# Graph layer: layer norm, edge gather, sorted segment sum, two-layer MLP

A Trainium2 kernel in Tile, and a series of changes to it. Each change is traced through the code, then its result is given.

The kernel normalises node rows, writes them to DRAM as `h_rows`, and keeps a three-part bf16 copy in SBUF as `hp`. Edges, sorted by destination, are taken in groups of `P * G`; the rows of some columns come by indirect DMA and, from group `F0` on, those of the last `H` columns by one-hot matmuls, `slots_of` and then `pick`. `messages` adds the edge attributes and applies Relu into `msg`, `window_sum` multiplies `msg` by a one-hot of window slots into PSUM, and `sum_into_z` adds that window to `z` on VectorE, `LAG` groups behind. Finished blocks of `z` go through `hidden`, `result` and `store`, and edges that did not fit a window or a rank are added at the end under `tc.If`. Slots, releases and tracked accesses of the pooled tiles order the engines; PSUM offers eight banks for the tags `rows`, `half`, `pick` and `agg`.

## The reference

~~~python
import numpy as np
import jax
import jax.numpy as jnp
def _softmax(x, axis=-1):
    return jax.nn.softmax(x, axis=axis)
def _gelu(x):
    return jax.nn.gelu(x, approximate=True)
def _silu(x):
    return jax.nn.silu(x)
def _sigmoid(x):
    return jax.nn.sigmoid(x)
def _layernorm(x, axis=-1, eps=1e-05):
    m = jnp.mean(x, axis=axis, keepdims=True)
    v = jnp.var(x, axis=axis, keepdims=True)
    return (x - m) / jnp.sqrt(v + eps)
def _scatter_add(tgt, idx, src, axis=0):
    return tgt.at[idx].add(src)
def _segment_sum(src, seg, n):
    return jax.ops.segment_sum(src, seg, n)
kernel_name = 'mk_gnn_preln_d1_gnn_r8_fca230'
def setup_inputs(seed: int=0):
    np.random.seed(seed)
    _w = jnp.asarray
    def _rec_inputs():
        import jax
        import jax.numpy as jnp
        _gk = jax.random.key(seed)
        x = -0.000202 + 1 * jax.random.normal(jax.random.fold_in(_gk, 1), (6250, 64), jnp.float32)
        _s = jax.random.randint(jax.random.fold_in(_gk, 2), (100000,), 0, 6250, jnp.int32)
        _d = jax.random.randint(jax.random.fold_in(_gk, 3), (100000,), 0, 6250, jnp.int32)
        _loop = jnp.arange(6250, dtype=jnp.int32)
        src = jnp.concatenate([_s, _d, _loop])
        dst = jnp.concatenate([_d, _s, _loop])
        _o = jnp.argsort(dst, stable=True)
        src = src[_o]
        dst = dst[_o]
        edge_attr_64 = -5.16925e-05 + 1.00005 * jax.random.normal(jax.random.fold_in(_gk, 11), (206250, 64), jnp.float32)
        return (x, src, dst, edge_attr_64)
    x, src, dst, edge_attr_64 = _rec_inputs()
    def _L0_gnn_setup():
        import jax, jax.numpy as jnp
        import numpy as np
        N_NODES = 12500
        N_EDGES = 200000
        D = 64
        key = jax.random.key(seed)
        ks = jax.random.split(key, 7)
        x = jax.random.normal(ks[0], (N_NODES, D), dtype=jnp.float32)
        edge_index = jax.random.randint(ks[1], (2, N_EDGES), 0, N_NODES, dtype=jnp.int64)
        edge_attr = jax.random.normal(ks[2], (N_EDGES, D), dtype=jnp.float32)
        s = 1.0 / np.sqrt(D)
        W1 = jax.random.normal(ks[3], (D, D), dtype=jnp.float32) * s
        b1 = jnp.zeros((D,), dtype=jnp.float32)
        W2 = jax.random.normal(ks[4], (D, D), dtype=jnp.float32) * s
        b2 = jnp.zeros((D,), dtype=jnp.float32)
        return {'x': x, 'edge_index': edge_index, 'edge_attr': edge_attr, 'W1': W1, 'b1': b1, 'W2': W2, 'b2': b2}
    _L0_gnn_all = _L0_gnn_setup()
    _L0_gnn_in = {k: v for k, v in _L0_gnn_all.items() if k in ('W1', 'b1', 'W2', 'b2')}
    del _L0_gnn_all
    return {'x': x, 'src': src, 'dst': dst, 'edge_attr_64': edge_attr_64, 'L0_gnn_W1': _L0_gnn_in['W1'], 'L0_gnn_b1': _L0_gnn_in['b1'], 'L0_gnn_W2': _L0_gnn_in['W2'], 'L0_gnn_b2': _L0_gnn_in['b2']}
def reference(x, src, dst, edge_attr_64, L0_gnn_W1, L0_gnn_b1, L0_gnn_W2, L0_gnn_b2):
    import jax
    import jax.numpy as jnp
    def _L0_gnn_ref(x, edge_index, edge_attr, W1, b1, W2, b2):
        import jax, jax.numpy as jnp
        import numpy as np
        N_NODES = 12500
        N_EDGES = 200000
        D = 64
        src = edge_index[0]
        dst = edge_index[1]
        msg = jax.nn.relu(x[src] + edge_attr)
        agg = jax.ops.segment_sum(msg, dst, num_segments=x.shape[0])
        h = x + agg
        h = jax.nn.relu(h @ W1 + b1)
        return h @ W2 + b2
    edge_index = jnp.stack([src, dst])
    h = jnp.maximum(_layernorm(x, axis=-1), 0.0)
    x = x + _L0_gnn_ref(h, edge_index, edge_attr_64, L0_gnn_W1, L0_gnn_b1, L0_gnn_W2, L0_gnn_b2)
    return x
_drawn_inputs = setup_inputs
def setup_inputs(seed=0):
    import zlib
    import numpy as np
    out = dict(_drawn_inputs(seed))
    spreads = {'L0_gnn_b1': (0.0, 0.8), 'L0_gnn_b2': (0.0, 0.8)}
    factors = {}
    for name, (base, spread) in spreads.items():
        noise = np.random.default_rng([zlib.crc32(name.encode()), seed]).standard_normal(out[name].shape)
        drawn = base * np.exp(spread * noise) if base else spread * noise
        out[name] = jnp.asarray(drawn.astype(out[name].dtype))
    for name, factor in factors.items():
        out[name] = (out[name] * factor).astype(out[name].dtype)
    return out
~~~

## The kernel

This version passes the check below.

~~~python
from contextlib import ExitStack
import concourse.bass as bass
import concourse.tile as tile
from concourse import mybir
from concourse.bass import ds
from concourse.masks import make_identity
from concourse._compat import with_exitstack
F32 = mybir.dt.float32
I32 = mybir.dt.int32
I16 = mybir.dt.int16
BF16 = mybir.dt.bfloat16
F16 = mybir.dt.float16
AF = mybir.ActivationFunctionType
ALU = mybir.AluOpType
AX = mybir.AxisListType
DVE = mybir.EngineType.DVE
N, E, D = 6250, 206250, 64
P = 128
G = 6
GE = P * G
NG = E // GE
TE = E - NG * GE
TP, TG = 71, 6
assert TP * TG == TE
TJ = 3
TD = TJ * P - (TE - P)
C = NG * G
CT = TJ + 1
CP = C + G
W = 32
WB = 512
R = 4
NB = N // (P * R)
TN = N - NB * P * R
EPS = 1e-5
LOOK = 12
AHEAD = 9
LAG = 2
AB = 4
RV = 16
H = 3
PP, RR = 112, 56
NP = PP * RR
assert (PP - 1) * RR < N <= NP
LASTR = N - (PP - 1) * RR
PARTS, BB = 28, 2
assert PARTS * BB == RR
S = 32
Q = PARTS * S // P
XC = 14
RAW = 5
F0 = RAW
KS = (NG + 1 - F0) // 2
assert F0 + 2 * KS == NG + 1
SETS = 3
assert KS % SETS == 0
NCH = KS // SETS
CC = SETS * 2 * H
ROUND = 1.5 * 2 ** 23
BIAS, STEP = 4096, 512
CHECKS = [NG // 4, NG // 2, 3 * NG // 4, NG - 6]
READY = [min(NG, -(-E * P * R * (c + 1) // (N * GE)) + 1) for c in range(NB)]
@with_exitstack
def kernel_body(
    ctx: ExitStack,
    tc: tile.TileContext,
    x: bass.AP,
    src_main: bass.AP,
    src_tail: bass.AP,
    dst_main: bass.AP,
    dst_tail: bass.AP,
    edge_attr: bass.AP,
    w1: bass.AP,
    b1: bass.AP,
    w2: bass.AP,
    b2: bass.AP,
    out: bass.AP,
):
    nc = tc.nc
    ctx.enter_context(tc.manual_schedule())
    const = ctx.enter_context(tc.tile_pool(name="const", bufs=1))
    edge = ctx.enter_context(tc.tile_pool(name="edge", bufs=LOOK))
    work = ctx.enter_context(tc.tile_pool(name="work", bufs=2))
    rank = ctx.enter_context(tc.tile_pool(name="rank", bufs=2))
    dram = ctx.enter_context(tc.tile_pool(name="dram", bufs=1, space=bass.MemoryType.DRAM))
    psum = ctx.enter_context(tc.tile_pool(name="psum", bufs=2, space=bass.MemoryType.PSUM))
    src_sb = const.tile([P, CP], I32, name="src_sb")
    dst_sb = const.tile([P, CP], I32, name="dst_sb")
    FIRST = (F0 + 2 * 2 * SETS) * G
    nc.sync.dma_start(out=src_sb[:, :FIRST], in_=src_main[:, :FIRST])
    ln_stack = ExitStack()
    lnp = ln_stack.enter_context(tc.tile_pool(name="ln", bufs=2))
    x_sb = lnp.tile([PP, RR, D], F32, name="x_sb", bufs=1)
    eps_sb = const.tile([P, 1], F32, name="eps_sb")
    nc.vector.memset(eps_sb, EPS)
    low = PP // 32 * 32
    nc.vector.memset(x_sb[low:PP, LASTR:].rearrange("p r d -> p (r d)"), 0.0)
    for r in range(0, RR, XC):
        nc.sync.dma_start(
            out=x_sb[:PP - 1, r:r + XC].rearrange("p r d -> p (r d)"),
            in_=x[:(PP - 1) * RR, :].rearrange("(p r) d -> p r d", r=RR)[:, r:r + XC].rearrange("p r d -> p (r d)"),
        )
        if r == 0:
            nc.sync.dma_start(out=x_sb[PP - 1:, :LASTR].rearrange("p r d -> p (r d)"),
                              in_=x[(PP - 1) * RR:, :].rearrange("(p r) d -> p (r d)", r=LASTR))
    nc.scalar.dma_start(out=src_sb[:, FIRST:C], in_=src_main[:, FIRST:])
    warm = const.tile([P, 1], F32, name="warm")
    nc.scalar.activation(warm, eps_sb, AF.Sqrt)
    def tail_load(t_sb, tail):
        flat = tail.rearrange("p j -> (p j)")
        nc.scalar.dma_start(out=t_sb[:, CP - CT:CP - 1], in_=flat[:TJ * P].rearrange("(p j) -> p j", j=TJ))
        nc.scalar.dma_start(out=t_sb[:, CP - 1:], in_=flat[TE - P:].rearrange("(p j) -> p j", j=1))
    nc.vector.memset(src_sb[:, C:CP - CT], 0.0)
    nc.vector.memset(dst_sb[:, C:CP - CT], 0.0)
    tail_load(src_sb, src_tail)
    nc.scalar.dma_start(out=dst_sb[:, :C], in_=dst_main)
    tail_load(dst_sb, dst_tail)
    w1_sb = const.tile([P, D], F32, name="w1_sb")
    w2_sb = const.tile([D, D], F32, name="w2_sb")
    b1_sb = const.tile([D, 1], F32, name="b1_sb")
    b2_sb = const.tile([P, D], F32, name="b2_sb")
    ident = lnp.tile([P, P], F32, name="ident", bufs=1)
    make_identity(nc, ident)
    slots = const.tile([P, WB], F32, name="slots")
    nc.gpsimd.iota(slots, pattern=[[1, WB]], base=1, channel_multiplier=0,
                   allow_small_or_imprecise_dtypes=True)
    ones = const.tile([P, P], F32, name="ones")
    nc.vector.memset(ones, 1.0)
    from0 = const.tile([P, S], F32, name="from0")
    nc.gpsimd.iota(from0, pattern=[[1, S]], base=0, channel_multiplier=0, allow_small_or_imprecise_dtypes=True)
    ident_b = const.tile([P, P], BF16, name="ident_b")
    nc.vector.tensor_copy(ident_b, ident)
    ones_b = const.tile([P, P], BF16, name="ones_b")
    nc.vector.memset(ones_b, 1.0)
    upper = const.tile([P, P], BF16, name="upper")
    nc.gpsimd.affine_select(out=upper, in_=ones_b, compare_op=ALU.is_gt, fill=0.0, base=0,
                            pattern=[[1, P]], channel_multiplier=-1)
    ids = const.tile([P, Q], F32, name="ids")
    for j in range(P // S):
        nc.gpsimd.iota(ids[j * S:(j + 1) * S], pattern=[[STEP * (P // S), Q]], base=BIAS + STEP * j,
                       channel_multiplier=1, allow_small_or_imprecise_dtypes=True)
    nodes_of = const.tile([P, BB], F32, name="nodes_of")
    nc.gpsimd.iota(nodes_of, pattern=[[PP, BB]], base=1, channel_multiplier=1, allow_small_or_imprecise_dtypes=True)
    hp = const.tile([PP, RR, 3, D], BF16, name="hp")
    h_rows = dram.tile([NP, D], F32, name="h_rows")
    z = const.tile([P, N + W], F32, name="z")
    nc.vector.memset(z[D:], 0.0)
    nc.vector.memset(z[:D, N:], 0.0)
    def attr_load(ea, g):
        if g < NG:
            nc.sync.dma_start(out=ea.rearrange("p j d -> p (j d)"),
                              in_=edge_attr[g * GE:(g + 1) * GE, :].rearrange("(p j) d -> p (j d)", j=G))
        else:
            nc.sync.dma_start(out=ea[:, G - CT:G - 1].rearrange("p j d -> p (j d)"),
                              in_=edge_attr[C * P:(C + TJ) * P, :].rearrange("(p j) d -> p (j d)", j=TJ))
            nc.sync.dma_start(out=ea[:, G - 1, :], in_=edge_attr[E - P:, :])
    def gather(xg, idx, n, rows):
        for j in range(n):
            nc.gpsimd.indirect_dma_start(
                out=xg[:, j, :], out_offset=None, in_=rows[:, :],
                in_offset=bass.IndirectOffsetOnAxis(ap=idx[:, j:j + 1], axis=0))
    def first_col(g):
        return 0 if g < NG else G - CT
    def pool_cols(g):
        return G - H if g >= F0 else G
    def load(g):
        ea = edge.tile([P, G, D], F32, name="ea")
        attr_load(ea, g)
        lo, hi = first_col(g), pool_cols(g)
        if g < RAW:
            xg = lnp.tile([P, G, D], F32, name="xr", bufs=RAW)
        else:
            xg = edge.tile([P, G - H, D], F32, name="xg")
        gather(xg[:, lo:], src_sb[:, g * G + lo:g * G + hi], hi - lo, x if g < RAW else h_rows)
        return ea, xg
    def cols_of(g):
        return slice(g * G + first_col(g), (g + 1) * G)
    loaded = [load(g) for g in range(RAW)]
    part = const.tile([P, NCH, CC], BF16, name="part")
    node = const.tile([P, NCH, CC], BF16, name="node")
    code = const.tile([P, NCH, CC], F32, name="code")
    of_part = const.tile([P, PARTS], F32, name="of_part")
    nc.vector.tensor_copy(of_part, from0[:, :PARTS])
    def of_sets(t_sb, c0, c1):
        g0, g1 = F0 + c0 * 2 * SETS, F0 + c1 * 2 * SETS
        return t_sb[:, g0 * G:g1 * G].rearrange("p (g j) -> p g j", j=G)[:, :, G - H:]
    def places(c0, c1):
        n = c1 - c0
        src = of_sets(src_sb, c0, c1)
        at = lambda t: t.rearrange("p c (g j) -> p (c g) j", j=H)
        row = lnp.tile([P, n, CC], F32, name="row", bufs=1)
        off = lnp.tile([P, n, CC], F32, name="off", bufs=1)
        second = lnp.tile([P, n, CC], F32, name="second", bufs=1)
        nc.vector.tensor_scalar(at(row), src, 1.0 / RR, 0.5 / RR - 0.5, op0=ALU.mult, op1=ALU.add)
        nc.vector.tensor_scalar(row, row, ROUND, ROUND - 1.0, op0=ALU.add, op1=ALU.subtract)
        nc.vector.scalar_tensor_tensor(at(off), at(row), float(-RR), src, op0=ALU.mult, op1=ALU.add)
        nc.vector.tensor_scalar(second, off, float(PARTS - RR), None, op0=ALU.is_ge)
        nc.vector.scalar_tensor_tensor(off, second, float(-PARTS), off, op0=ALU.mult, op1=ALU.add)
        nc.vector.scalar_tensor_tensor(node[:, c0:c1], second, float(PP), row, op0=ALU.mult, op1=ALU.add)
        nc.vector.tensor_scalar(part[:, c0:c1], off, float(RR), None, op0=ALU.add)
        nc.vector.tensor_scalar(code[:, c0:c1], off, float(STEP), float(BIAS + STEP * RR), op0=ALU.mult, op1=ALU.add)
    spot_rows = dram.tile([NCH * CC, P], BF16, name="spot_rows")
    ats, counts, marks, holds, ranks, spot_i = {}, {}, {}, {}, {}, {}
    def rank_at(c):
        ats[c] = rank.tile([P, CC, PARTS], BF16, name="at")
        nc.vector.tensor_tensor(ats[c], part[:, c].unsqueeze(2).to_broadcast([P, CC, PARTS]),
                                of_part.unsqueeze(1).to_broadcast([P, CC, PARTS]), ALU.is_equal)
    def rank_count(c):
        before = psum.tile([P, 2 * SETS, H, PARTS], F32, name="rows", bufs=2)
        at = ats[c].rearrange("p (g j) m -> p g j m", j=H)
        nc.tensor.matmul(before, upper, at, start=True, stop=False)
        for d in range(1, H):
            nc.tensor.matmul(before[:, :, d:], ones_b, at[:, :, :H - d], start=False, stop=(d == H - 1))
        counts[c] = before.rearrange("p g j m -> p (g j) m")
    def rank_of(c):
        mine = rank.tile([P, CC, PARTS], F16, name="mine", bufs=1)
        nc.vector.tensor_tensor(mine, counts.pop(c), ats[c], ALU.mult)
        ranks[c] = rank.tile([P, CC], F32, name="rank_of")
        nc.vector.tensor_reduce(ranks[c], mine, AX.X, ALU.add)
        spot_i[c] = rank.tile([P, CC], I16, name="spot_i")
        nc.vector.tensor_tensor(spot_i[c], ranks[c], code[:, c], ALU.add)
    def rank_marks(c):
        marks[c] = rank.tile([P, CC, PARTS], BF16, name="marks")
        nc.vector.tensor_tensor(marks[c], ats.pop(c), node[:, c].unsqueeze(2).to_broadcast([P, CC, PARTS]), ALU.mult)
    def rank_holds(c):
        holds[c] = rank.tile([P, CC, S], BF16, name="holds")
        nc.vector.tensor_tensor(holds[c], ranks[c].unsqueeze(2).to_broadcast([P, CC, S]),
                                from0.unsqueeze(1).to_broadcast([P, CC, S]), ALU.is_equal)
    def rank_fits(c):
        mine = of_sets(slot, c, c + 1)
        nc.vector.scalar_tensor_tensor(mine, ranks.pop(c).rearrange("p (g j) -> p g j", j=H), float(S), mine,
                                       op0=ALU.is_lt, op1=ALU.mult)
    def rank_turn(c):
        turned = psum.tile([CC, P], BF16, name="rows", bufs=2)
        nc.tensor.transpose(turned, spot_i.pop(c).bitcast(BF16), ident_b)
        sp = rank.tile([CC, P], BF16, name="sp")
        nc.scalar.copy(sp, turned)
        nc.sync.dma_start(out=spot_rows[c * CC:(c + 1) * CC, :], in_=sp)
    lines = {}
    def source(c):
        ps = psum.tile([PARTS, 2 * SETS, S], F32, name="rows", bufs=2)
        mk, oh = marks.pop(c), holds.pop(c)
        for i in range(2 * SETS):
            for t in range(H):
                nc.tensor.matmul(ps[:, i], mk[:, i * H + t, :], oh[:, i * H + t, :], start=(t == 0), stop=(t == H - 1))
        col = rank.tile([PARTS, 2 * SETS * S], I16, name="source")
        nc.scalar.copy(col, ps.rearrange("m i s -> m (i s)"))
        lines[c] = dram.tile([SETS, PARTS, 2 * S], I16, name="source_row", bufs=3)
        nc.sync.dma_start(out=lines[c].rearrange("k m s -> m k s"), in_=col.rearrange("m (k s) -> m k s", k=SETS))
    def ln_head(r):
        n = XC
        xv = x_sb[:, r:r + n]
        s = lnp.tile([PP, n], F32, name="ln_s")
        nc.vector.tensor_reduce(s, xv, AX.X, ALU.add)
        nc.vector.tensor_scalar_mul(s, s, 1.0 / D)
        nc.vector.tensor_tensor(xv, xv, s.unsqueeze(2).to_broadcast([PP, n, D]), ALU.subtract)
        sq = lnp.tile([PP, n, D], F32, name="ln_sq")
        nc.scalar.activation(sq, xv, AF.Square)
        return r, sq
    def ln_rows(r, sq):
        n = XC
        h = x_sb[:, r:r + n]
        v = lnp.tile([PP, n], F32, name="ln_v")
        nc.vector.tensor_reduce(v, sq, AX.X, ALU.add)
        nc.scalar.activation(v, v, AF.Sqrt, bias=eps_sb[:PP], scale=1.0 / D)
        nc.vector.reciprocal(v, v)
        nc.vector.scalar_tensor_tensor(h, h, 0.0, v.unsqueeze(2).to_broadcast([PP, n, D]),
                                       op0=ALU.max, op1=ALU.mult)
        nc.sync.dma_start(
            out=h_rows.rearrange("(p r) d -> p r d", r=RR)[:, r:r + n].rearrange("p r d -> p (r d)"),
            in_=h.rearrange("p r d -> p (r d)"),
        )
        return r, h
    def ln_turn(r, h):
        zv = z[:D, :NP].rearrange("d (p r) -> d p r", r=RR)
        for i in range(0, XC, 4):
            n = min(4, XC - i)
            pt = psum.tile([D, 4, PP], F32, name="rows", bufs=2)
            for u in range(n):
                nc.tensor.transpose(pt[:, u, :], h[:, i + u, :], ident[:PP, :PP])
            nc.scalar.copy(zv[:, :, r + i:r + i + n], pt[:, :n].rearrange("d u p -> d p u"))
    def ln_parts(r, h):
        hv = hp[:, r:r + XC]
        rest = lnp.tile([PP, XC, D], F32, name="rest")
        nc.scalar.copy(hv[:, :, 0], h)
        yield
        nc.vector.tensor_tensor(rest, h, hv[:, :, 0], ALU.subtract)
        nc.scalar.copy(hv[:, :, 1], rest)
        yield
        nc.vector.tensor_tensor(hv[:, :, 2], rest, hv[:, :, 1], ALU.subtract)
    def combine(xg, ea, n):
        nc.vector.tensor_tensor(xg[:, :n], xg[:, :n], ea[:, :n], ALU.add)
        msg = work.tile([P, G, D], F32, name="msg", bufs=3)
        nc.scalar.activation(msg[:, :n], xg[:, :n], AF.Relu)
        return msg
    left = const.tile([P, CP], I16, name="left")
    flag = const.tile([1, 1], I32, name="flag")
    most = const.tile([P, len(CHECKS)], F32, name="most")
    def find_left(i):
        lo = CHECKS[i - 1] * G if i else 0
        hi = CHECKS[i] * G if i + 1 < len(CHECKS) else CP
        lf, sl = left[:, lo:hi], slot[:, lo:hi]
        nc.vector.tensor_scalar(lf, sl, 1.0, None, op0=ALU.is_lt)
        nc.vector.scalar_tensor_tensor(lf, sl, float(W), lf, op0=ALU.is_gt, op1=ALU.add)
        nc.vector.scalar_tensor_tensor(lf, dst_sb[:, lo:hi], 1.0, lf, op0=ALU.add, op1=ALU.mult)
        if hi == CP:
            nc.vector.memset(left[:TD, CP - 1:], 0.0)
        nc.vector.tensor_reduce(most[:, i:i + 1], lf, AX.X, ALU.max)
        if hi < CP:
            return
        nc.vector.tensor_reduce(most[:, :1], most, AX.X, ALU.max)
        pf = psum.tile([P, R * D], F32, name="rows", bufs=2)
        nc.tensor.matmul(pf[0:1, 0:1], most[:, :1], ones[:, 0:1], start=True, stop=True)
        done = const.tile([1, NG + 1], F32, name="done")
        for c in range(-1, NB):
            to = READY[c + 1] + 1 if c + 1 < NB else NG + 1
            fr = READY[c] + 1 if c >= 0 else 0
            if fr < to:
                nc.vector.memset(done[:, fr:to], float(P * R * (c + 1)))
        nc.vector.tensor_tensor(done, base, done, ALU.is_lt)
        late = const.tile([1, 1], F32, name="late")
        nc.vector.tensor_reduce(late, done, AX.X, ALU.max)
        nc.vector.tensor_tensor(flag, late, pf[0:1, 0:1], ALU.add)
    starts = {}
    def window_start(g):
        if g % RV == 0:
            n = min(RV, NG + 1 - g)
            _, vals = nc.values_load_multi_w_load_instructions(
                dst_sb[0:1, g * G:(g + n - 1) * G + 1:G], engines=(DVE,), min_val=0, max_val=N - 1,
                skip_runtime_bounds_check_because="dst holds numbers of nodes")
            for k, v in enumerate(vals):
                starts[g + k] = v
        return starts.pop(g)
    backs, sources, spots, found, picked, halves, picks = {}, {}, {}, {}, {}, {}, {}
    def source_load(k):
        sources[k] = rank.tile([P, PARTS * 2 * S], I16, name="sources")
        nc.sync.dma_start(out=sources[k][:PP], in_=lines[k // SETS][k % SETS].rearrange("(o m) s -> o (m s)", o=1)
                          .to_broadcast([PP, PARTS * 2 * S]))
    def spot_load(k):
        spots[k] = rank.tile([P, 2 * H * P], BF16, name="spots")
        nc.sync.dma_start(out=spots[k], in_=spot_rows[k * 2 * H:(k + 1) * 2 * H, :]
                          .rearrange("(o t) s -> o (t s)", o=1).to_broadcast([P, 2 * H * P]))
    def find(k, b):
        if b == 0:
            found[k] = hot.tile([P, BB, PARTS, 2, S], BF16, name="found")
        nc.vector.tensor_scalar(found[k][:PP, b].rearrange("p m i s -> p (m i s)"), sources[k][:PP],
                                nodes_of[:PP, b:b + 1], None, op0=ALU.is_equal)
        if b == BB - 1:
            sources.pop(k)
    def back(k, q0, q1):
        if q0 == 0:
            backs[k] = hot.tile([P, Q, 2 * H, P], BF16, name="backs")
        for q in range(q0, q1):
            nc.vector.tensor_scalar(backs[k][:, q].rearrange("p t s -> p (t s)"), spots[k].bitcast(I16),
                                    ids[:, q:q + 1], None, op0=ALU.is_equal)
        if q1 == Q:
            spots.pop(k)
    J = P // S
    def slots_of(k, n0):
        ps = psum.tile([P, 2, 3 * D], F32, name="half", bufs=2)
        for u in range(2):
            i, q = divmod(n0 + u, Q)
            for b in range(BB):
                for j in range(J):
                    m = q * J + j
                    nc.tensor.matmul(ps[j * S:(j + 1) * S, u], found[k][:PP, b, m, i, :],
                                     hp[:, b * PARTS + m].rearrange("p t d -> p (t d)"),
                                     start=(b == 0), stop=(b == BB - 1))
        if n0 == 0:
            picked[k] = hot.tile([P, 2 * Q, 3 * D], BF16, name="picked")
        halves[k, n0] = ps
    def slots_out(k, n0):
        nc.scalar.copy(picked[k][:, n0:n0 + 2], halves.pop((k, n0)))
    def pick(g, cols):
        k, i = divmod(g - F0, 2)
        if cols[0] == 0:
            picks[g] = psum.tile([P, H, D], F32, name="pick", bufs=2)
        for u in cols:
            for q in range(Q):
                for t in range(3):
                    nc.tensor.matmul(picks[g][:, u], backs[k][:, q, i * H + u, :],
                                     picked[k][:, i * Q + q, t * D:(t + 1) * D],
                                     start=(q == 0 and t == 0), stop=(q == Q - 1 and t == 2))
    def norm_edges(xg):
        s = work.tile([P, G], F32, name="raw_s")
        nc.vector.tensor_reduce(s, xg, AX.X, ALU.add)
        nc.vector.tensor_scalar_mul(s, s, 1.0 / D)
        nc.vector.tensor_tensor(xg, xg, s.unsqueeze(2).to_broadcast([P, G, D]), ALU.subtract)
        sq = work.tile([P, G, D], F32, name="msg", bufs=3)
        nc.scalar.activation(sq, xg, AF.Square)
        fill()
        v = work.tile([P, G], F32, name="raw_v")
        nc.vector.tensor_reduce(v, sq, AX.X, ALU.add)
        nc.scalar.activation(v, v, AF.Sqrt, bias=eps_sb, scale=1.0 / D)
        fill()
        nc.vector.reciprocal(v, v)
        nc.vector.scalar_tensor_tensor(xg, xg, 0.0, v.unsqueeze(2).to_broadcast([P, G, D]),
                                       op0=ALU.max, op1=ALU.mult)
    aggs, hots, taken, msgs, banks = {}, {}, {}, {}, []
    def sum_into_z(g):
        at = window_start(g)
        nc.vector.tensor_tensor(z[:, ds(at, W)], z[:, ds(at, W)], aggs.pop(g), ALU.add)
    def one_hot(g):
        lo = first_col(g)
        n = G - lo
        oh = work.tile([P, G, W], F32, name="oh")
        nc.vector.tensor_tensor(
            oh[:, lo:], slot[:, cols_of(g)].unsqueeze(2).to_broadcast([P, n, W]),
            slots[:, :W].unsqueeze(1).to_broadcast([P, n, W]), ALU.is_equal)
        hots[g] = oh
    def enter(g):
        if g <= NG and g not in taken:
            taken[g] = loaded[g] if g < RAW else load(g)
    def messages(g):
        lo, m = first_col(g), pool_cols(g)
        ea, xg = taken.pop(g)
        if g < RAW:
            norm_edges(xg)
        nc.vector.tensor_tensor(ea[:, lo:m], ea[:, lo:m], xg[:, lo:m], ALU.add)
        if m < G:
            nc.vector.tensor_tensor(ea[:, m:], ea[:, m:], picks.pop(g), ALU.add)
        msg = work.tile([P, G, D], F32, name="msg", bufs=3)
        nc.scalar.activation(msg[:, lo:], ea[:, lo:], AF.Relu)
        msgs[g] = msg
    def window_sum(g):
        lo, oh, msg = first_col(g), hots.pop(g), msgs.pop(g)
        if g % AB == 0:
            banks.append(psum.tile([P, AB, W], F32, name="agg", bufs=2))
        pa = banks[-1][:, g % AB]
        for j in range(lo, G):
            i = (j - lo) % 2
            nc.tensor.matmul(pa[i * D:(i + 1) * D], msg[:, j, :], oh[:, j, :], start=(j < lo + 2), stop=(j >= G - 2))
        aggs[g] = pa
    xbs = {}
    def old_rows(c):
        n0 = c * P * R
        p, r = (P, R) if c < NB else (TN, 1)
        xb = work.tile([P, R, D], F32, name="xb")
        nc.sync.dma_start(out=xb[:p, :r].rearrange("p r d -> p (r d)"),
                          in_=x[n0:n0 + p * r, :].rearrange("(p r) d -> p (r d)", r=r))
        return xb
    def hidden(c):
        n0 = c * P * R
        p, r = (P, R) if c < NB else (TN, 1)
        p1 = psum.tile([D, P * R], F32, name="rows", bufs=2)
        nc.tensor.matmul(p1[:, :p * r], w1_sb, z[:, n0:n0 + p * r], start=True, stop=True)
        xb = xbs.pop(c) if c in xbs else old_rows(c)
        h1 = work.tile([D, R, P], F32, name="h1")
        nc.scalar.activation(h1[:, :r, :p], p1[:, :p * r].rearrange("d (p r) -> d r p", r=r), AF.Relu, bias=b1_sb)
        return h1, xb
    def result(c, h1, xb):
        n0 = c * P * R
        p, r = (P, R) if c < NB else (TN, 1)
        p2 = psum.tile([P, R * D], F32, name="rows", bufs=2)
        for k in range(r):
            nc.tensor.matmul(p2[:p, k * D:(k + 1) * D], h1[:, k, :p], w2_sb, start=True, stop=True)
        o = work.tile([P, R, D], F32, name="o")
        nc.scalar.copy(o[:p, :r].rearrange("p r d -> p (r d)"), p2[:p, :r * D])
        return o, xb
    def store(c, o, xb):
        n0 = c * P * R
        p, r = (P, R) if c < NB else (TN, 1)
        nc.vector.tensor_tensor(xb[:p, :r], xb[:p, :r], b2_sb[:p].unsqueeze(1).to_broadcast([p, r, D]), ALU.add)
        nc.vector.tensor_tensor(o[:p, :r], o[:p, :r], xb[:p, :r], ALU.add)
        nc.sync.dma_start(out=out[n0:n0 + p * r, :].rearrange("(p r) d -> p (r d)", r=r),
                          in_=o[:p, :r].rearrange("p r d -> p (r d)"))
    hid, res = {}, {}
    def blocks_behind(g):
        for c in sorted(res):
            store(c, *res.pop(c))
        for c in sorted(hid):
            res[c] = result(c, *hid.pop(c))
        for c in range(NB):
            if READY[c] == g:
                hid[c] = hidden(c)
    def chunk(i, then):
        if i % (2 * SETS) == 0 and 0 <= i // (2 * SETS) < NCH:
            then(i // (2 * SETS))
    def is_set(k):
        return 0 <= k < KS
    def half(g):
        k, i = divmod(g - F0, 2)
        first = ((0, 2), (8, 10))[i]
        later = ((4, 6), (12,))[i]
        now = is_set(k + 1)
        enter(g + AHEAD)
        if i == 0:
            if is_set(k + 3):
                source_load(k + 3)
        elif is_set(k + 3):
            spot_load(k + 3)
        if g >= 1:
            window_sum(g - 1)
        if now:
            for n0 in first:
                slots_of(k + 1, n0)
                slots_out(k + 1, n0)
        if g >= LAG:
            sum_into_z(g - LAG)
            blocks_behind(g - LAG)
        messages(g)
        if g < NG:
            pick(g + 1, (0, 1))
        if now:
            for n0 in later:
                slots_of(k + 1, n0)
                slots_out(k + 1, n0)
        if g < NG:
            pick(g + 1, (2,))
        one_hot(g)
        if i == 0:
            if is_set(k + 1):
                back(k + 1, 4, Q)
            if is_set(k + 2):
                find(k + 2, 0)
        else:
            if is_set(k + 2):
                back(k + 2, 0, 4)
                find(k + 2, 1)
        at = g - F0
        chunk(at + 14, rank_at)
        chunk(at + 13, rank_count)
        chunk(at + 12, rank_of)
        chunk(at + 11, rank_marks)
        chunk(at + 11, rank_turn)
        chunk(at + 10, rank_holds)
        chunk(at + 10, rank_fits)
        chunk(at + 9, source)
        if g in CHECKS:
            find_left(CHECKS.index(g))
    def fill():
        while split:
            if next(split[0], True) is None:
                return
            split.pop(0)
    slot = const.tile([P, CP], I16, name="slot")
    base = const.tile([1, NG + 1], F32, name="base")
    def slots_of_edges():
        nc.vector.tensor_copy(dst_sb[0:1, C:C + 1], dst_sb[0:1, CP - CT:CP - CT + 1])
        nc.vector.tensor_copy(base, dst_sb[0:1, 0:C + 1:G])
        pb = psum.tile([P, P * R], F32, name="rows", bufs=2)
        nc.tensor.matmul(pb[:, :NG + 1], ones[0:1, :], base, start=True, stop=True)
        nc.vector.scalar_tensor_tensor(
            slot[:, :C].rearrange("p (g j) -> p g j", j=G),
            dst_sb[:, :C].rearrange("p (g j) -> p g j", j=G), 1.0,
            pb[:, :NG].unsqueeze(2).to_broadcast([P, NG, G]), op0=ALU.add, op1=ALU.subtract)
        nc.vector.scalar_tensor_tensor(
            slot[:, CP - CT:], dst_sb[:, CP - CT:], 1.0,
            pb[:, NG:NG + 1].to_broadcast([P, CT]), op0=ALU.add, op1=ALU.subtract)
        nc.vector.memset(slot[:TD, CP - 1:], 0.0)
        nc.vector.memset(slot[:, C:CP - CT], 1.0)
    heads, rows = [], []
    places(0, 2)
    rank_at(0)
    rank_count(0)
    for r in range(0, RR, XC):
        heads.append(ln_head(r))
        if r == 0:
            rank_of(0)
            rank_marks(0)
            rank_holds(0)
        if len(heads) > 1:
            rows.append(ln_rows(*heads[-2]))
        if r == XC:
            rank_turn(0)
            source(0)
    rows.append(ln_rows(*heads[-1]))
    split = [ln_parts(*r) for r in rows]
    nc.sync.dma_start(out=w1_sb[:D], in_=w1)
    nc.sync.dma_start(out=w1_sb[D:], in_=w1)
    nc.sync.dma_start(out=w2_sb, in_=w2)
    nc.sync.dma_start(out=b1_sb, in_=b1.rearrange("(d o) -> d o", o=1))
    nc.sync.dma_start(out=b2_sb, in_=b2.rearrange("(o d) -> o d", o=1).to_broadcast([P, D]))
    slots_of_edges()
    for r in rows:
        ln_turn(*r)
    rank_fits(0)
    for g in range(AHEAD):
        enter(g)
    places(2, NCH)
    for k in (0, 1):
        source_load(k)
        spot_load(k)
    for g in range(RAW):
        enter(g + AHEAD)
        messages(g)
        one_hot(g)
        if g == 0:
            rank_at(1)
            rank_count(1)
        if g == 1:
            rank_of(1)
            rank_marks(1)
            rank_turn(1)
        if g == 2:
            rank_holds(1)
            rank_fits(1)
            source(1)
        if g == 3:
            rank_at(2)
            rank_count(2)
        if g >= 1:
            window_sum(g - 1)
        if g > LAG:
            sum_into_z(g - LAG - 1)
    sum_into_z(RAW - LAG - 1)
    while split:
        fill()
    ln_stack.close()
    hot = ctx.enter_context(tc.tile_pool(name="hot", bufs=2))
    find(0, 0)
    find(0, 1)
    back(0, 0, Q)
    for n0 in range(0, 2 * Q, 2):
        slots_of(0, n0)
        slots_out(0, n0)
    source_load(2)
    spot_load(2)
    pick(F0, (0, 1, 2))
    find(1, 0)
    find(1, 1)
    back(1, 0, 4)
    for g in range(F0, NG + 1):
        half(g)
    xbs[NB] = old_rows(NB)
    for c in sorted(hid):
        res[c] = result(c, *hid.pop(c))
    window_sum(NG)
    for c in sorted(res):
        store(c, *res.pop(c))
    for g in range(NG + 1 - LAG, NG + 1):
        sum_into_z(g)
    store(NB, *result(NB, *hidden(NB)))
    def all_windows(msg, lf, n):
        for w in range(0, N, WB):
            wn = min(WB, N - w)
            lw = work.tile([P, G], F32, name="lw")
            nc.vector.tensor_scalar(lw[:, :n], lf, float(w), None, op0=ALU.subtract)
            pw = psum.tile([D, WB], F32, name="rows", bufs=2)
            for j in range(n):
                ow = work.tile([P, WB], F32, name="ow")
                nc.vector.tensor_scalar(ow[:, :wn], slots[:, :wn], lw[:, j:j + 1], None, op0=ALU.is_equal)
                nc.tensor.matmul(pw[:, :wn], msg[:, j, :], ow[:, :wn], start=(j == 0), stop=(j == n - 1))
            nc.vector.tensor_tensor(z[:D, w:w + wn], z[:D, w:w + wn], pw[:, :wn], ALU.add)
    any_left = nc.values_load(flag[0:1, 0:1], min_val=0, max_val=P * N)
    with tc.If(any_left > 0):
        with tc.For_i(0, NG, 1) as i:
            idx = work.tile([P, G], I32, name="idx")
            lf = work.tile([P, G], F32, name="lf")
            nc.vector.tensor_copy(idx, src_sb[:, ds(i * G, G)])
            nc.vector.tensor_copy(lf, left[:, ds(i * G, G)])
            ea = edge.tile([P, G, D], F32, name="ea")
            nc.sync.dma_start(out=ea.rearrange("p j d -> p (j d)"),
                              in_=edge_attr[ds(i * GE, GE), :].rearrange("(p j) d -> p (j d)", j=G))
            xa = hot.tile([P, G, D], F32, name="xa")
            gather(xa, idx, G, h_rows)
            all_windows(combine(xa, ea, G), lf, G)
        ea = edge.tile([P, G, D], F32, name="ea")
        attr_load(ea, NG)
        xa = hot.tile([P, G, D], F32, name="xa")
        gather(xa[:, G - CT:], src_sb[:, CP - CT:], CT, h_rows)
        all_windows(combine(xa[:, G - CT:], ea[:, G - CT:], CT), left[:, CP - CT:], CT)
        for c in range(NB + 1):
            store(c, *result(c, *hidden(c)))
_OUTS = [((N, D), 'float32')]
def kernel(x, src, dst, edge_attr_64, L0_gnn_W1, L0_gnn_b1, L0_gnn_W2, L0_gnn_b2):
    import numpy as _np
    import concourse.bacc as _bacc
    import concourse.tile as _tile
    from concourse import mybir as _mybir
    from concourse.bass_utils import run_bass_kernel_spmd as _run
    def groups(a):
        a = _np.asarray(a)
        main = a[:NG * GE].reshape(NG, P, G).transpose(1, 0, 2).reshape(P, NG * G)
        return main, a[NG * GE:].reshape(TP, TG)
    src_main, src_tail = groups(src)
    dst_main, dst_tail = groups(dst)
    ins = {
        "x": x, "src_main": src_main, "src_tail": src_tail, "dst_main": dst_main, "dst_tail": dst_tail,
        "edge_attr": edge_attr_64, "w1": L0_gnn_W1, "b1": L0_gnn_b1, "w2": L0_gnn_W2, "b2": L0_gnn_b2,
    }
    nc = _bacc.Bacc("TRN2", target_bir_lowering=False, num_devices=1)
    arrays, args = {}, []
    for name, a in ins.items():
        a = _np.ascontiguousarray(a)
        arrays[f"in_{name}_dram"] = a
        args.append(nc.dram_tensor(f"in_{name}_dram", a.shape, _mybir.dt.from_np(a.dtype), kind="ExternalInput").ap())
    for i, (shape, dtype) in enumerate(_OUTS):
        dt = _mybir.dt.from_np(_np.dtype(dtype))
        args.append(nc.dram_tensor(f"out_{i}_dram", shape, dt, kind="ExternalOutput").ap())
    with _tile.TileContext(nc) as tc:
        kernel_body(tc, *args)
    r = _run(nc, [arrays], core_ids=[0])
    got = tuple(r.results[0][f"out_{i}_dram"] for i in range(len(_OUTS)))
    return got[0]
~~~

## The check

Each version is built for the chip and then run in the instruction-level simulator with its race detector on. The run must end, and the outputs must be finite and agree with the reference within bounds. A version can fail by a data race (a PSUM bank conflict among them), a semaphore race, a deadlock, NaN or inf, wrong values, a read of memory that it has not written, or a refusal by the build. The simulator fills memory that was never written with NaN and refuses most reads of bytes that still belong to an earlier tile. Tile gives a tile its slot at its first write; tiles of one tag take their slots in the order in which the code first writes them, while other ready work may be reordered; a deadlock over slots is found when the kernel is built.

## Change 1, to the kernel above

~~~diff
--- before.py
+++ after.py
@@ -373,14 +373,15 @@
         nc.scalar.copy(picked[k][:, n0:n0 + 2], halves.pop((k, n0)))
     def pick(g, cols):
         k, i = divmod(g - F0, 2)
-        if cols[0] == 0:
-            picks[g] = psum.tile([P, H, D], F32, name="pick", bufs=2)
+        ps = picks[g]
         for u in cols:
             for q in range(Q):
-                for t in range(3):
-                    nc.tensor.matmul(picks[g][:, u], backs[k][:, q, i * H + u, :],
-                                     picked[k][:, i * Q + q, t * D:(t + 1) * D],
-                                     start=(q == 0 and t == 0), stop=(q == Q - 1 and t == 2))
+                nc.tensor.matmul(ps[:, u, :3].rearrange("p t d -> p (t d)"), backs[k][:, q, i * H + u, :],
+                                 picked[k][:, i * Q + q], start=(q == 0), stop=(q == Q - 1))
+    def room(g):
+        ea, m = taken[g][0], G - H
+        picks[g] = pick_banks[g % 2]
+        nc.scalar.copy(picks[g][:, :H, 3], ea[:, m:])
     def norm_edges(xg):
         s = work.tile([P, G], F32, name="raw_s")
         nc.vector.tensor_reduce(s, xg, AX.X, ALU.add)
@@ -396,7 +397,8 @@
         nc.vector.reciprocal(v, v)
         nc.vector.scalar_tensor_tensor(xg, xg, 0.0, v.unsqueeze(2).to_broadcast([P, G, D]),
                                        op0=ALU.max, op1=ALU.mult)
-    aggs, hots, taken, msgs, banks = {}, {}, {}, {}, []
+    aggs, hots, taken, msgs = {}, {}, {}, {}
+    pick_banks = [psum.tile([P, H + 1, 4, D], F32, name=f"pick{i}", bufs=1) for i in range(2)]
     def sum_into_z(g):
         at = window_start(g)
         nc.vector.tensor_tensor(z[:, ds(at, W)], z[:, ds(at, W)], aggs.pop(g), ALU.add)
@@ -418,15 +420,13 @@
             norm_edges(xg)
         nc.vector.tensor_tensor(ea[:, lo:m], ea[:, lo:m], xg[:, lo:m], ALU.add)
         if m < G:
-            nc.vector.tensor_tensor(ea[:, m:], ea[:, m:], picks.pop(g), ALU.add)
+            nc.vector.tensor_reduce(ea[:, m:], picks.pop(g)[:, :H].rearrange("p j t d -> p j d t"), AX.X, ALU.add)
         msg = work.tile([P, G, D], F32, name="msg", bufs=3)
         nc.scalar.activation(msg[:, lo:], ea[:, lo:], AF.Relu)
         msgs[g] = msg
     def window_sum(g):
         lo, oh, msg = first_col(g), hots.pop(g), msgs.pop(g)
-        if g % AB == 0:
-            banks.append(psum.tile([P, AB, W], F32, name="agg", bufs=2))
-        pa = banks[-1][:, g % AB]
+        pa = pick_banks[g % 2][:, H].rearrange("p t d -> p (t d)")[:, g // 2 % AB * W:][:, :W]
         for j in range(lo, G):
             i = (j - lo) % 2
             nc.tensor.matmul(pa[i * D:(i + 1) * D], msg[:, j, :], oh[:, j, :], start=(j < lo + 2), stop=(j >= G - 2))
@@ -491,22 +491,22 @@
             spot_load(k + 3)
         if g >= 1:
             window_sum(g - 1)
+        if g < NG:
+            room(g + 1)
         if now:
             for n0 in first:
                 slots_of(k + 1, n0)
                 slots_out(k + 1, n0)
+        if g < NG:
+            pick(g + 1, (0, 1, 2))
         if g >= LAG:
             sum_into_z(g - LAG)
             blocks_behind(g - LAG)
         messages(g)
-        if g < NG:
-            pick(g + 1, (0, 1))
         if now:
             for n0 in later:
                 slots_of(k + 1, n0)
                 slots_out(k + 1, n0)
-        if g < NG:
-            pick(g + 1, (2,))
         one_hot(g)
         if i == 0:
             if is_set(k + 1):
@@ -616,6 +616,7 @@
         slots_out(0, n0)
     source_load(2)
     spot_load(2)
+    room(F0)
     pick(F0, (0, 1, 2))
     find(1, 0)
     find(1, 1)
~~~

The change moves the window sums into spare columns of two fixed two-bank `pick_banks` tiles, copies `ea` into PSUM through `room`, and lets `tensor_reduce` add parts and attributes. Two things are to be checked: whether no `start` flag from `pick` or `window_sum` clears written-bits of a group still accumulating in their shared bank, and whether `room(g + 1)` and `pick(g + 1)` overwrite only columns `messages(g - 1)` has read.

Each `pick_banks` tile is `[P, H + 1, 4, D]`, 4096 bytes: columns 0 and 1 fill one bank, column 2 and the window columns share the next. The Trainium skill (PSUM — Partial Sum Buffer) states that a start clears written-bits of the whole bank on the quadrants written and keeps the data outside its own output. In `half(g)`, `window_sum(g - 1)` issues six matmuls together, its two accumulations on partitions 0–63 and 64–127. The seven matmuls per column of `pick(g + 1)` follow on TensorE, where matmuls complete in program order. Each group is finished when the next `start` clears its bits, and its data stays for `sum_into_z`.

Groups `g - 1` and `g + 1` share a tile. `messages(g - 1)` reduced `[:, :H]` in the preceding half, so its tracked read stands before `room(g + 1)` and `pick(g + 1)`; `messages(g)` reads the other tile. `room` writes `[:, :H, 3]` and `pick` writes `[:, u, :3]`, so every reduced element is written. With `rows` and `half`, two banks each, PSUM holds eight.

Verdict: it passes the check.

Result: the version passed the check.

## Change 2, to the kernel above

~~~diff
--- before.py
+++ after.py
@@ -16,7 +16,7 @@
 DVE = mybir.EngineType.DVE
 N, E, D = 6250, 206250, 64
 P = 128
-G = 6
+G = 8
 GE = P * G
 NG = E // GE
 TE = E - NG * GE
@@ -27,16 +27,16 @@
 C = NG * G
 CT = TJ + 1
 CP = C + G
-W = 32
+W = 48
 WB = 512
 R = 4
 NB = N // (P * R)
 TN = N - NB * P * R
 EPS = 1e-5
-LOOK = 12
-AHEAD = 9
+LOOK = 9
+AHEAD = 6
 LAG = 2
-AB = 4
+AB = 8
 RV = 16
 H = 3
 PP, RR = 112, 56
@@ -48,7 +48,7 @@
 S = 32
 Q = PARTS * S // P
 XC = 14
-RAW = 5
+RAW = 4
 F0 = RAW
 KS = (NG + 1 - F0) // 2
 assert F0 + 2 * KS == NG + 1
@@ -373,14 +373,18 @@
         nc.scalar.copy(picked[k][:, n0:n0 + 2], halves.pop((k, n0)))
     def pick(g, cols):
         k, i = divmod(g - F0, 2)
-        if cols[0] == 0:
-            picks[g] = psum.tile([P, H, D], F32, name="pick", bufs=2)
+        ps, lo = picks[g][len(picks[g]) - 2 + (cols[0] > 0)]
         for u in cols:
             for q in range(Q):
-                for t in range(3):
-                    nc.tensor.matmul(picks[g][:, u], backs[k][:, q, i * H + u, :],
-                                     picked[k][:, i * Q + q, t * D:(t + 1) * D],
-                                     start=(q == 0 and t == 0), stop=(q == Q - 1 and t == 2))
+                nc.tensor.matmul(ps[:, u - lo, :3].rearrange("p t d -> p (t d)"), backs[k][:, q, i * H + u, :],
+                                 picked[k][:, i * Q + q], start=(q == 0), stop=(q == Q - 1))
+    def room(g):
+        ea, m = taken[g][0], G - H
+        picks[g] = []
+        for lo, n in ((0, 2), (2, 1)):
+            ps = psum.tile([P, 2, 4, D], F32, name="pick", bufs=3)
+            nc.scalar.copy(ps[:, :n, 3], ea[:, m + lo:m + lo + n])
+            picks[g].append((ps, lo))
     def norm_edges(xg):
         s = work.tile([P, G], F32, name="raw_s")
         nc.vector.tensor_reduce(s, xg, AX.X, ALU.add)
@@ -418,14 +422,15 @@
             norm_edges(xg)
         nc.vector.tensor_tensor(ea[:, lo:m], ea[:, lo:m], xg[:, lo:m], ALU.add)
         if m < G:
-            nc.vector.tensor_tensor(ea[:, m:], ea[:, m:], picks.pop(g), ALU.add)
+            for (ps, at), n in zip(picks.pop(g), (2, 1)):
+                nc.vector.tensor_reduce(ea[:, m + at:m + at + n], ps[:, :n].rearrange("p j t d -> p j d t"), AX.X, ALU.add)
         msg = work.tile([P, G, D], F32, name="msg", bufs=3)
         nc.scalar.activation(msg[:, lo:], ea[:, lo:], AF.Relu)
         msgs[g] = msg
     def window_sum(g):
         lo, oh, msg = first_col(g), hots.pop(g), msgs.pop(g)
         if g % AB == 0:
-            banks.append(psum.tile([P, AB, W], F32, name="agg", bufs=2))
+            banks.append(psum.tile([P, AB, W], F32, name="agg", bufs=1))
         pa = banks[-1][:, g % AB]
         for j in range(lo, G):
             i = (j - lo) % 2
@@ -500,6 +505,7 @@
             blocks_behind(g - LAG)
         messages(g)
         if g < NG:
+            room(g + 1)
             pick(g + 1, (0, 1))
         if now:
             for n0 in later:
@@ -616,7 +622,9 @@
         slots_out(0, n0)
     source_load(2)
     spot_load(2)
-    pick(F0, (0, 1, 2))
+    room(F0)
+    pick(F0, (0, 1))
+    pick(F0, (2,))
     find(1, 0)
     find(1, 1)
     back(1, 0, 4)
~~~

The change widens groups to `G = 8` and windows to `W = 48`, splits each pick over two of three `pick` slots filled through `room`, and gives `agg` one slot of eight columns. Two things are to be checked: whether every `sum_into_z` read of the old `agg` tile can come before `window_sum` first writes the next, and whether `messages(g)` frees the `pick` slots `room(g + 1)` needs.

An `agg` tile is 8 × 48 floats, one bank; with two for `rows`, two for `half` and three for `pick`, PSUM holds eight. A new `agg` tile starts in `window_sum(8m)`, called from `half(8m + 1)`. Groups up to `8m - 2` have been added by then, and `sum_into_z(8m - 1)` stands below it in that half. The first write of the new tile waits for this add. The add is VectorE work that needs the matmuls of `window_sum(8m - 1)`, placed in `half(8m)`, and `z`; neither needs `window_sum(8m)`. It is ready work that can go first, so the slot is freed and no circle forms.

`room(g + 1)` first writes two `pick` tiles, directly after `messages(g)`. Group `g` holds two of three slots, so the tile of columns 0 and 1 takes the third. The tile of column 2 takes a slot released by a `tensor_reduce` of `messages(g)`, whose matmuls were placed in `half(g - 1)`, or for group `F0` before the loop. The reductions read `ps[:, :2]` and `ps[:, :1]`, which `room` and `pick` fill in all four parts.

Verdict: it passes the check.

Result: the version passed the check.

## Change 3, on top of change 2

~~~diff
--- before.py
+++ after.py
@@ -16,7 +16,7 @@
 DVE = mybir.EngineType.DVE
 N, E, D = 6250, 206250, 64
 P = 128
-G = 8
+G = 6
 GE = P * G
 NG = E // GE
 TE = E - NG * GE
@@ -27,14 +27,14 @@
 C = NG * G
 CT = TJ + 1
 CP = C + G
-W = 48
+W = 32
 WB = 512
 R = 4
 NB = N // (P * R)
 TN = N - NB * P * R
 EPS = 1e-5
-LOOK = 9
-AHEAD = 6
+LOOK = 12
+AHEAD = 9
 LAG = 2
 AB = 8
 RV = 16
@@ -48,7 +48,7 @@
 S = 32
 Q = PARTS * S // P
 XC = 14
-RAW = 4
+RAW = 5
 F0 = RAW
 KS = (NG + 1 - F0) // 2
 assert F0 + 2 * KS == NG + 1
@@ -400,7 +400,8 @@
         nc.vector.reciprocal(v, v)
         nc.vector.scalar_tensor_tensor(xg, xg, 0.0, v.unsqueeze(2).to_broadcast([P, G, D]),
                                        op0=ALU.max, op1=ALU.mult)
-    aggs, hots, taken, msgs, banks = {}, {}, {}, {}, []
+    aggs, hots, taken, msgs = {}, {}, {}, {}
+    bank = psum.tile([P, AB, W], F32, name="agg", bufs=1)
     def sum_into_z(g):
         at = window_start(g)
         nc.vector.tensor_tensor(z[:, ds(at, W)], z[:, ds(at, W)], aggs.pop(g), ALU.add)
@@ -429,9 +430,7 @@
         msgs[g] = msg
     def window_sum(g):
         lo, oh, msg = first_col(g), hots.pop(g), msgs.pop(g)
-        if g % AB == 0:
-            banks.append(psum.tile([P, AB, W], F32, name="agg", bufs=1))
-        pa = banks[-1][:, g % AB]
+        pa = bank[:, g % AB]
         for j in range(lo, G):
             i = (j - lo) % 2
             nc.tensor.matmul(pa[i * D:(i + 1) * D], msg[:, j, :], oh[:, j, :], start=(j < lo + 2), stop=(j >= G - 2))
~~~

The change restores `G = 6`, `W = 32` and their depths, and replaces the rotating `agg` tiles with one tile, `bank`, allocated once and indexed by `g % AB`. Two things are to be checked: whether `sum_into_z` has read a column of `bank` before `window_sum` writes that column again, and whether three `pick` slots suffice for the order of `messages(g)` and `room(g + 1)`.

`bank` is `[P, AB, W]`, 8 × 32 floats or 1024 bytes, one PSUM bank; `rows` and `half` take two each and `pick` three, eight in all. `window_sum(g)` writes column `g % AB` from `half(g + 1)`. The column's previous owner is group `g - 8`, and `sum_into_z(g - 8)` stands in `half(g - 6)`, or for groups 0 to 2 in and directly after the loop `for g in range(RAW)`. The read is seven halves earlier in the code and touches the same tile, so the later matmuls are ordered behind it. Each column is read before it is written again.

Every group from `F0` on takes two `pick` tiles in `room`. In `half(g)`, `messages(g)` pops `picks[g]` and reduces both tiles, and `room(g + 1)` stands below it. Its first tile takes the slot that group `g` does not hold; its second takes one freed by those reductions. They read matmuls of `pick(g, ...)`, placed in `half(g - 1)` or before the loop, and wait for nothing in `room(g + 1)`. Three slots suffice.

Verdict: it passes the check.

Result: the version passed the check.

## Change 4, on top of change 3

~~~diff
--- before.py
+++ after.py
@@ -400,8 +400,7 @@
         nc.vector.reciprocal(v, v)
         nc.vector.scalar_tensor_tensor(xg, xg, 0.0, v.unsqueeze(2).to_broadcast([P, G, D]),
                                        op0=ALU.max, op1=ALU.mult)
-    aggs, hots, taken, msgs = {}, {}, {}, {}
-    bank = psum.tile([P, AB, W], F32, name="agg", bufs=1)
+    aggs, hots, taken, msgs, banks = {}, {}, {}, {}, []
     def sum_into_z(g):
         at = window_start(g)
         nc.vector.tensor_tensor(z[:, ds(at, W)], z[:, ds(at, W)], aggs.pop(g), ALU.add)
@@ -423,14 +422,16 @@
             norm_edges(xg)
         nc.vector.tensor_tensor(ea[:, lo:m], ea[:, lo:m], xg[:, lo:m], ALU.add)
         if m < G:
-            for (ps, at), n in zip(picks.pop(g), (2, 1)):
-                nc.vector.tensor_reduce(ea[:, m + at:m + at + n], ps[:, :n].rearrange("p j t d -> p j d t"), AX.X, ALU.add)
+            for (ps, lo), n in zip(picks.pop(g), (2, 1)):
+                nc.vector.tensor_reduce(ea[:, m + lo:m + lo + n], ps[:, :n].rearrange("p j t d -> p j d t"), AX.X, ALU.add)
         msg = work.tile([P, G, D], F32, name="msg", bufs=3)
         nc.scalar.activation(msg[:, lo:], ea[:, lo:], AF.Relu)
         msgs[g] = msg
     def window_sum(g):
         lo, oh, msg = first_col(g), hots.pop(g), msgs.pop(g)
-        pa = bank[:, g % AB]
+        if g % AB == 0:
+            banks.append(psum.tile([P, AB, W], F32, name="agg", bufs=1))
+        pa = banks[-1][:, g % AB]
         for j in range(lo, G):
             i = (j - lo) % 2
             nc.tensor.matmul(pa[i * D:(i + 1) * D], msg[:, j, :], oh[:, j, :], start=(j < lo + 2), stop=(j >= G - 2))
~~~

The change returns `window_sum` to a new one-slot `agg` tile every `AB` groups and renames the loop variable in `messages` from `at` to `lo`. Two things are to be checked: whether the last `sum_into_z` reads of an `agg` tile can precede the first write of its successor, and whether the `lo` that bounds the Relu into `msg` covers every column `window_sum` reads.

`window_sum` makes a new `agg` tile at every multiple of eight. `window_sum(8m)` is called in `half(8m + 1)`, above `sum_into_z(8m - 1)`, the last reader of the old tile. That add is VectorE work which needs matmuls of `half(8m)`, `z` and a start loaded from `dst_sb`, none of which needs the waiting write, so it can go ahead of it. The single slot changes hands in order.

`messages` sets `lo` from `first_col(g)`, which is 0 for every group but the last. For `g >= F0`, `m` is 3 and the loop `for (ps, lo), n in zip(picks.pop(g), (2, 1))` runs over the pairs that `room` stored, with `lo` 0 and then 2. After it `lo` is 2, so the Relu writes `msg[:, 2:]`. Group 5 is the first to run the loop.

In `half(6)`, `window_sum(5)` takes its own `lo` of 0 and reads `msg[:, j, :]` from `j = 0`. Columns 0 and 1 were not written for this tile; its slot, one of three, still carries bytes of an earlier `msg` tile. TensorE's first matmul reads them, and on a chip stale rows would enter `z`.

Verdict: it reads memory that it has not written, or goes out of bounds.

Result: the version read memory that it had not written, or went out of bounds.

~~~text
RuntimeError: Attempt to read data for sbuf tensor msg_1032 (id: 142) accessed memory that's potentially conflicting with
  - msg_705 (line 427, id: 121)
~~~

## Change 5, on top of change 2

~~~diff
--- before.py
+++ after.py
@@ -400,7 +400,8 @@
         nc.vector.reciprocal(v, v)
         nc.vector.scalar_tensor_tensor(xg, xg, 0.0, v.unsqueeze(2).to_broadcast([P, G, D]),
                                        op0=ALU.max, op1=ALU.mult)
-    aggs, hots, taken, msgs, banks = {}, {}, {}, {}, []
+    aggs, hots, taken, msgs = {}, {}, {}, {}
+    bank = psum.tile([P, AB, W], F32, name="agg", bufs=1)
     def sum_into_z(g):
         at = window_start(g)
         nc.vector.tensor_tensor(z[:, ds(at, W)], z[:, ds(at, W)], aggs.pop(g), ALU.add)
@@ -422,16 +423,14 @@
             norm_edges(xg)
         nc.vector.tensor_tensor(ea[:, lo:m], ea[:, lo:m], xg[:, lo:m], ALU.add)
         if m < G:
-            for (ps, at), n in zip(picks.pop(g), (2, 1)):
-                nc.vector.tensor_reduce(ea[:, m + at:m + at + n], ps[:, :n].rearrange("p j t d -> p j d t"), AX.X, ALU.add)
+            for (ps, lo), n in zip(picks.pop(g), (2, 1)):
+                nc.vector.tensor_reduce(ea[:, m + lo:m + lo + n], ps[:, :n].rearrange("p j t d -> p j d t"), AX.X, ALU.add)
         msg = work.tile([P, G, D], F32, name="msg", bufs=3)
         nc.scalar.activation(msg[:, lo:], ea[:, lo:], AF.Relu)
         msgs[g] = msg
     def window_sum(g):
         lo, oh, msg = first_col(g), hots.pop(g), msgs.pop(g)
-        if g % AB == 0:
-            banks.append(psum.tile([P, AB, W], F32, name="agg", bufs=1))
-        pa = banks[-1][:, g % AB]
+        pa = bank[:, g % AB]
         for j in range(lo, G):
             i = (j - lo) % 2
             nc.tensor.matmul(pa[i * D:(i + 1) * D], msg[:, j, :], oh[:, j, :], start=(j < lo + 2), stop=(j >= G - 2))
~~~

The change puts the window sums in one fixed `bank` tile at `G = 8` and renames the loop variable in `messages` from `at` to `lo`. Two things are to be checked: whether the `lo` used by the Relu after that loop still equals `first_col(g)`, so `msg` is written wherever `window_sum` reads, and whether each column of `bank` is read by `sum_into_z` before its reuse.

With `G = 8` and `RAW = 4`, `messages` first sets `lo` from `first_col(g)`, 0 for every group but the last. From group 4 on, `m` is 5, so the loop `for (ps, lo), n in zip(picks.pop(g), (2, 1))` runs. Its pairs were stored by `room` with `lo` 0 and 2, and 2 is left behind. The Relu then writes `msg[:, 2:]`, six of eight columns.

In `half(5)`, `window_sum(4)` computes its own `lo` of 0 and reads `msg[:, 0, :]`. That column was not written for this tile; its slot is one of three shared with the earlier `msg` and `sq` tiles of the tag, whose bytes it still holds. The matmul reads them, and a chip would sum stale rows. A second fault waits in the last group: there `first_col` is 4, and the Relu from 2 reads `ea` columns that `attr_load` did not fill. Group 4 comes first.

`bank` itself is sound: column `g % AB` is written in `half(g + 1)`, and its old owner `g - 8` was read by `half(g - 6)`.

Verdict: it reads memory that it has not written, or goes out of bounds.

Result: the version read memory that it had not written, or went out of bounds.

~~~text
RuntimeError: Attempt to read data for sbuf tensor msg_1026 (id: 129) accessed memory that's potentially conflicting with
  - msg_711 (line 393, id: 112)
~~~

## Change 6, on top of change 2

~~~diff
--- before.py
+++ after.py
@@ -400,7 +400,8 @@
         nc.vector.reciprocal(v, v)
         nc.vector.scalar_tensor_tensor(xg, xg, 0.0, v.unsqueeze(2).to_broadcast([P, G, D]),
                                        op0=ALU.max, op1=ALU.mult)
-    aggs, hots, taken, msgs, banks = {}, {}, {}, {}, []
+    aggs, hots, taken, msgs = {}, {}, {}, {}
+    bank = psum.tile([P, AB, W], F32, name="agg", bufs=1)
     def sum_into_z(g):
         at = window_start(g)
         nc.vector.tensor_tensor(z[:, ds(at, W)], z[:, ds(at, W)], aggs.pop(g), ALU.add)
@@ -429,9 +430,7 @@
         msgs[g] = msg
     def window_sum(g):
         lo, oh, msg = first_col(g), hots.pop(g), msgs.pop(g)
-        if g % AB == 0:
-            banks.append(psum.tile([P, AB, W], F32, name="agg", bufs=1))
-        pa = banks[-1][:, g % AB]
+        pa = bank[:, g % AB]
         for j in range(lo, G):
             i = (j - lo) % 2
             nc.tensor.matmul(pa[i * D:(i + 1) * D], msg[:, j, :], oh[:, j, :], start=(j < lo + 2), stop=(j >= G - 2))
~~~

The change replaces the `agg` tile made every `AB` groups with one tile, `bank`, allocated once and indexed by `g % AB`, keeping `G = 8` and `W = 48`. Two things are to be checked: whether `sum_into_z` reads each column of `bank` before `window_sum` rewrites it, and whether a `start` flag in `bank` leaves intact the finished sums of other columns still unread.

`bank` holds eight columns of 48 floats, 1536 bytes, one PSUM bank, so the count stays at two `rows`, two `half`, three `pick` and one `agg`. `window_sum(g)` writes column `g % AB` from `half(g + 1)`. Group `g - 8` used the column before it, and `sum_into_z(g - 8)` stands in `half(g - 6)`, or for groups 0 and 1 in and directly after the loop over `range(RAW)`. The read and the later write touch one tile and the read comes first in the code, so the write is ordered behind it.

In `window_sum`, `j` of `lo` and `lo + 1` carry `start`, one on partitions 0–63 and one on 64–127. Each clears written-bits across the bank in its own two quadrants and leaves the data of other columns untouched, so neither disturbs the other's accumulation. TensorE completes matmuls in program order, so the sums of earlier groups had their last matmul before this `start`. Until their reuse those columns are only read, by `sum_into_z` on VectorE, and that data is intact.

Verdict: it passes the check.

Result: the version passed the check.

## Change 7, on top of change 3

~~~diff
--- before.py
+++ after.py
@@ -36,7 +36,7 @@
 LOOK = 12
 AHEAD = 9
 LAG = 2
-AB = 8
+AB = 4
 RV = 16
 H = 3
 PP, RR = 112, 56
~~~

The change lowers `AB` from eight to four, so the fixed `bank` tile has four columns of windows that `window_sum` cycles through. Two things are to be checked: whether `sum_into_z`, running `LAG` groups behind, has read `bank[:, g % AB]` before `window_sum` writes that column for a later group, and whether a `start` flag in `bank` preserves finished sums still waiting in other columns.

`bank` becomes `[P, 4, 32]`, 512 bytes, still one PSUM bank, so the total remains eight. `window_sum(g)` runs in `half(g + 1)` and writes column `g % 4`; the column's previous owner is group `g - 4`. `sum_into_z(g - 4)` stands in `half(g - 2)`, three halves before the write, or for groups 0 to 2 in and directly after the loop over `range(RAW)`. For the first reuse, `window_sum(4)` in `half(5)`, the read is `sum_into_z(0)` in the loop over `range(RAW)` at `g = 3`. When `window_sum(g)` is placed in `half(g + 1)`, the columns not yet added are those of `g - 1` and `g` itself, two of four; in the loop over `range(RAW)` they are at most three. The read precedes the write on the same tile and orders it.

Each group issues its matmuls together, the first two starting on partitions 0–63 and 64–127. A `start` clears written-bits over the bank in its own quadrants and changes no data in other columns. Group `g - 1` has its last matmul ahead in TensorE's program order, in which matmuls complete, so its sum is whole and `sum_into_z` reads it unchanged.

Verdict: it passes the check.

Result: the version passed the check.

## Change 8, on top of change 3

~~~diff
--- before.py
+++ after.py
@@ -400,8 +400,7 @@
         nc.vector.reciprocal(v, v)
         nc.vector.scalar_tensor_tensor(xg, xg, 0.0, v.unsqueeze(2).to_broadcast([P, G, D]),
                                        op0=ALU.max, op1=ALU.mult)
-    aggs, hots, taken, msgs = {}, {}, {}, {}
-    bank = psum.tile([P, AB, W], F32, name="agg", bufs=1)
+    aggs, hots, taken, msgs, banks = {}, {}, {}, {}, []
     def sum_into_z(g):
         at = window_start(g)
         nc.vector.tensor_tensor(z[:, ds(at, W)], z[:, ds(at, W)], aggs.pop(g), ALU.add)
@@ -430,7 +429,9 @@
         msgs[g] = msg
     def window_sum(g):
         lo, oh, msg = first_col(g), hots.pop(g), msgs.pop(g)
-        pa = bank[:, g % AB]
+        if g % AB == 0:
+            banks.append(psum.tile([P, AB, W], F32, name="agg", bufs=2))
+        pa = banks[-1][:, g % AB]
         for j in range(lo, G):
             i = (j - lo) % 2
             nc.tensor.matmul(pa[i * D:(i + 1) * D], msg[:, j, :], oh[:, j, :], start=(j < lo + 2), stop=(j >= G - 2))
~~~

The change replaces the fixed `bank` tile with `agg` tiles made every eight groups from a tag with two slots. Two things are to be checked: whether the `rows`, `half`, `pick` and `agg` slots together fit the eight PSUM banks, and whether the trailing `sum_into_z` reads of one `agg` tile end before its slot is written again.

PSUM has eight banks of 2 KiB per partition, and each slot of a tag is padded to a whole bank. `rows` is made with `bufs=2`, its largest tile `[P, P * R]`, 2048 bytes: two banks. `half` is `[P, 2, 3 * D]`, 1536 bytes, with `bufs=2`: two banks. `pick` is `[P, 2, 4, D]`, 2048 bytes, with `bufs=3`: three banks. `agg` is `[P, AB, W]`, 8 × 32 floats or 1024 bytes; its line now says `bufs=2`, which takes two banks however small the tile is. The sum is 2 + 2 + 3 + 2 = 9 banks, 18 KiB, against the 16 KiB that a partition has. The pool `psum` cannot be placed.

The reads of `agg` are in order. The tile of groups `8m` to `8m + 7` is last read by `sum_into_z(8m + 7)` in `half(8m + 9)`, and its slot is next written by `window_sum(8m + 16)` in `half(8m + 17)`. The bank count alone decides, when the kernel is built.

Verdict: the build refuses it.

Result: the version was refused by the build.

~~~text
ValueError: Not enough space for pool "psum" with 18 kb per partition, max_allocated=0 in MemoryType.PSUM. There was 8 banks left
  Pool allocated at kernel.py:86
  line 700, in kernel: kernel_body(tc, *args)
~~~

## Change 9, on top of change 3

~~~diff
--- before.py
+++ after.py
@@ -423,8 +423,8 @@
             norm_edges(xg)
         nc.vector.tensor_tensor(ea[:, lo:m], ea[:, lo:m], xg[:, lo:m], ALU.add)
         if m < G:
-            for (ps, at), n in zip(picks.pop(g), (2, 1)):
-                nc.vector.tensor_reduce(ea[:, m + at:m + at + n], ps[:, :n].rearrange("p j t d -> p j d t"), AX.X, ALU.add)
+            for (ps, lo), n in zip(picks.pop(g), (2, 1)):
+                nc.vector.tensor_reduce(ea[:, m + lo:m + lo + n], ps[:, :n].rearrange("p j t d -> p j d t"), AX.X, ALU.add)
         msg = work.tile([P, G, D], F32, name="msg", bufs=3)
         nc.scalar.activation(msg[:, lo:], ea[:, lo:], AF.Relu)
         msgs[g] = msg
~~~

The change renames the loop variable from `at` to `lo` in the `messages` loop that reduces the two `pick` tiles into `ea`. Two things are to be checked: whether the `lo` bounding the Relu after that loop covers every column of `msg` that `window_sum` reads, and whether the two reductions write exactly the last `H` columns of `ea` for each group.

In `messages`, `lo, m = first_col(g), pool_cols(g)` gives 0 and 3 for groups 5 to 267. The loop header `for (ps, lo), n in zip(picks.pop(g), (2, 1))` now assigns to that same `lo`. `room` stored the pairs with `lo` 0 and 2, so the loop ends with `lo` equal to 2. The next lines make `msg` and run the Relu on `msg[:, lo:]`, so columns 2 to 5 are written. Groups below `RAW` skip the loop, because `pool_cols` is 6 for them; group 5 is the first affected. In `half(6)`, `window_sum(5)` sets its own `lo` to 0 and its first matmul reads `msg[:, 0, :]`. The tile's slot, one of three, still holds bytes of an earlier tile of the tag `msg`, and they were not replaced. A chip would add those stale rows to `z`.

The reductions are correct: inside the loop they write `ea[:, 3:5]` and then `ea[:, 5:6]`, exactly the last three columns. Only the value left in `lo` breaks the kernel.

Verdict: it reads memory that it has not written, or goes out of bounds.

Result: the version read memory that it had not written, or went out of bounds.

~~~text
RuntimeError: Attempt to read data for sbuf tensor msg_1032 (id: 142) accessed memory that's potentially conflicting with
  - msg_705 (line 428, id: 121)
~~~
